# A change to a kernel

A Trainium2 kernel in raw Bass for eight cores. Each change is traced through the code before it is run; then its result is given, and at the end why.

## The inputs

From the reference program:

~~~python
kernel_name = 'mk_adj_resnorm_d1_adj_r2_348090'
_drawn_inputs = setup_inputs
def setup_inputs(seed: int=0):
    np.random.seed(seed)
    _w = jnp.asarray
    def _rec_inputs():
        import jax
        import jax.numpy as jnp
        _gk = jax.random.key(seed)
        x = -9.806e-05 + 1 * jax.random.normal(jax.random.fold_in(_gk, 1), (8192, 128), jnp.float32)
        _w = (1.0 + jnp.arange(8192, dtype=jnp.float32)) ** (-0.5)
        _w = _w / _w.mean()
        _pij = jnp.clip(0.00195312 * _w[:, None] * _w[None, :], 0.0, 1.0)
        _a = jax.random.uniform(jax.random.fold_in(_gk, 2), (8192, 8192)) < _pij
        _a = jnp.logical_or(_a, jnp.eye(8192, dtype=bool))
        _af = _a.astype(jnp.float32)
        adj = _af
        return (x, adj)
    x, adj = _rec_inputs()
    def _L0_gnn_setup():
        import jax, jax.numpy as jnp
        import numpy as np
        N, F_IN, HEADS, F_OUT = (2048, 128, 4, 32)
        DENSITY = 0.05
        key = jax.random.key(seed)
        k_x, k_adj, k_w, k_as, k_ad, k_b = jax.random.split(key, 6)
        x = jax.random.normal(k_x, (N, F_IN), dtype=jnp.float32)
        adj = (jax.random.uniform(k_adj, (N, N)) < DENSITY).astype(jnp.float32)
        adj = jnp.maximum(adj, jnp.eye(N, dtype=jnp.float32))
        weight = jax.random.normal(k_w, (HEADS * F_OUT, F_IN), dtype=jnp.float32) * 0.1
        att_src = jax.random.normal(k_as, (1, HEADS, F_OUT), dtype=jnp.float32) * 0.1
        att_dst = jax.random.normal(k_ad, (1, HEADS, F_OUT), dtype=jnp.float32) * 0.1
        bias = jax.random.normal(k_b, (HEADS * F_OUT,), dtype=jnp.float32) * 0.1
        return {'x': x, 'adj_matrix': adj, 'weight': weight, 'att_src': att_src, 'att_dst': att_dst, 'bias': bias}
    _L0_gnn_all = _L0_gnn_setup()
    _L0_gnn_in = {k: v for k, v in _L0_gnn_all.items() if k in ('weight', 'att_src', 'att_dst', 'bias')}
    del _L0_gnn_all
    return {'x': x, 'adj': adj, 'L0_gnn_weight': _L0_gnn_in['weight'], 'L0_gnn_att_src': _L0_gnn_in['att_src'], 'L0_gnn_att_dst': _L0_gnn_in['att_dst'], 'L0_gnn_bias': _L0_gnn_in['bias']}
def setup_inputs(seed=0):
    import zlib
    import numpy as np
    out = dict(_drawn_inputs(seed))
    spreads = {}
    factors = {}
    for name, (base, spread) in spreads.items():
        noise = np.random.default_rng([zlib.crc32(name.encode()), seed]).standard_normal(out[name].shape)
        drawn = base * np.exp(spread * noise) if base else spread * noise
        out[name] = jnp.asarray(drawn.astype(out[name].dtype))
    for name, factor in factors.items():
        out[name] = (out[name] * factor).astype(out[name].dtype)
    return out
~~~

## The kernel

This version passes the check below.

~~~python
from contextlib import ExitStack
import numpy as np
import concourse.bass as bass
from concourse import mybir
ALU = mybir.AluOpType
ACT = mybir.ActivationFunctionType
AX = mybir.AxisListType
F32 = mybir.dt.float32
I32 = mybir.dt.int32
F16 = mybir.dt.float16
BF16 = mybir.dt.bfloat16
F8 = mybir.dt.float8e4
P = 128
NCORES = 8
STEEP = 2.0 ** 30
FEATURE_SCALE = 2.0 ** 15
LEAK = 0.2
EPS = 1e-5
RING = 8
ROUND = 1
CHUNK = 8
PIECE = 8
VALS = 3
EARLY_STEPS = 4
HIGH_LAG = 1
LOW_LAG = 2
PART = 2
LAST_BY_TILE = 4
CUT = 2.0 ** -6
GROUPS = ((0, 1), (1, 2), (2, 4), (4, 8))
PE_ORDER = "p0 d0 z d1 s0 s1 d2 s2 d3 s3 s4 s5 s6 p1 p2 s7 p3 t b p4 p5 p6 p7".split()
ACT_ORDER = "p0 d0 d1 d2 d3 c0 p1 c1 p2 p3 c2 e0 p4 p5 e1 h0 h1 q p6 p7 c3 e2 h2 h3 e3".split()
DVE_ORDER = ("l0 l1 z l2 t0 l3 f0 f1 l4 f2 f3 l5 l6 l7 f4 f5 c0 c1 f6 t1 k0 a k1 b c2 n0 g t2 r1 n1 w0 k2 f7 m0 w1 m1 x0 m2 x1 "
             "c3 n2 r2 t3 m3 k3 r3 x2 x3 w2 w3").split()
ROW_HEADS = (3, 2, 1, 0)
EARLY_ROUNDS = 4
AHEAD = 4
LEFT_OUT = 6
EARLY_LEFT = 3
BY_POOL = (2, 3)
ACT_HEADS = (2, 3, 2, 3, 2, 3, 2, 3)
FIRST_HEADS = (2, 2, 2, 2, 2, 2, 2, 2)
def gat_resnorm(nc, xT, x_own, adj, w_nat_in, w_t_in, att_src, att_dst, bias, out):
    K, N = xT.shape
    ND = x_own.shape[0]
    HEADS, FO = att_src.shape[1], att_src.shape[2]
    HF = HEADS * FO
    EXT = HF + 2 * HEADS
    NT, DT = N // P, ND // P
    NR, NCH, NPIECE = NT // ROUND, NT // CHUNK, 2 * NT // PIECE
    V = FO + 1
    HALF = 2 * V
    SPAN = 2 * HALF
    ROW = HEADS * V
    MERGED, LAST = HEADS - 1, HEADS - 1
    SHARED = MERGED * V
    FIRST_KIND = SHARED + HALF
    SECOND_KIND = FIRST_KIND + SHARED
    SUMS = SECOND_KIND + FIRST_KIND
    BANK = 512
    PER_BANK = BANK // EXT
    NH = ND // BANK
    NPART = DT // PART
    assert K == P and HF == P and ND == CHUNK * P and HEADS == 4 and SUMS <= BANK and DT == 8 and LEFT_OUT % PART == 0
    assert NCH == 8 and HEADS * NT <= 256 and EXT <= 136
    assert RING == NCH and NT % RING == 0 and ROUND == 1 and LAST_BY_TILE <= RING
    with ExitStack() as ctx:
        def sb(name, shape, dt=F32):
            return ctx.enter_context(nc.sbuf_tensor(name, shape, dt))
        def sem(name):
            return ctx.enter_context(nc.semaphore(name))
        ps = ctx.enter_context(nc.psum_tensor("ps", [P, DT, BANK], F32))
        feat = sb("feat", [P, NT, HEADS, SPAN], F16)
        x_cols = sb("x_cols", [P, NCH, ND])
        masks = sb("masks", [P, RING, HEADS, ND], F8)
        hs = sb("hs", [P, NT, EXT])
        d_rows = sb("d_rows", [P, HEADS, ND])
        val = sb("val", [P, VALS, PIECE * HF])
        s_all = sb("s_all", [P, NT, HEADS])
        wgt = sb("wgt", [P, 2, NT, HEADS])
        wgt_n = sb("wgt_n", [P, 2, NT, HEADS])
        w_s16 = sb("w_s16", [P, HEADS], BF16)
        w_abs = sb("w_abs", [P, HF + HEADS])
        x_max = sb("x_max", [P, NCH])
        size_w = sb("size_w", [P, HEADS])
        slack_w = sb("slack_w", [P, HEADS])
        ref_s = sb("ref_s", [P, HEADS])
        d_rel = sb("d_rel", [P, DT, HEADS])
        q_own = sb("q_own", [P, DT, HEADS + 1])
        part_max = sb("part_max", [P, HEADS + 1])
        row_max = sb("row_max", [HEADS + 1, 1])
        diag_max = sb("diag_max", [HEADS + 1, HEADS + 1])
        glob = sb("glob", [P, HEADS + 1])
        head_size = sb("head_size", [P, HEADS])
        inv_size = sb("inv_size", [P, HEADS])
        ident = sb("ident", [P, P])
        ones = sb("ones", [P, P])
        head_mask = sb("head_mask", [P, HEADS])
        w_nat = sb("w_nat", [P, K])
        att = sb("att", [P, 2])
        att_cols = sb("att_cols", [P, 8])
        w_ext = sb("w_ext", [P, EXT])
        w_rep = sb("w_rep", [P, HEADS, P])
        xb = sb("xb", [P, DT, HF])
        bias_rows = sb("bias_rows", [P, HF])
        inv_den = sb("inv_den", [P, DT, HEADS])
        stats = sb("stats", [P, DT, 6])
        mean_var = sb("mean_var", [P, DT, 2])
        var_eps = sb("var_eps", [P, DT])
        rstd = sb("rstd", [P, DT])
        minus_half = sb("minus_half", [P, DT])
        minus_mean = sb("minus_mean", [P, DT])
        shift = sb("shift", [P, DT])
        a_f8 = x_cols[:, :, :].bitcast(F8).rearrange("p c (j n) -> p (c j) n", n=ND)
        a_words = a_f8.bitcast(I32)
        m_words = masks[:, :, :, :].bitcast(I32)
        x16 = x_cols[:, :, :].bitcast(BF16).rearrange("p c (n k) -> p c n k", k=2)[:, :, :, 1]
        h_of = hs[:, :, 0:HF].rearrange("p t (h f) -> p t h f", h=HEADS)
        s_of = hs[:, :, HF:HF + HEADS]
        d_of = hs[:, 0:DT, HF + HEADS:EXT]
        wgt_s = w_rep[:, :, :].rearrange("p h (a b) -> p (h a b)", a=1).rearrange("p (k t h) -> p k t h", k=2, h=HEADS)
        hs_flat = hs[:, :, :].rearrange("p t k -> p (t k)")
        both_kinds = {True: ps[:, :, 0:2 * FIRST_KIND].rearrange("p t (q c) -> p t q c", q=2),
                      False: ps[:, :, 0:2 * ROW].rearrange("p t (q c) -> p t q c", q=2)}
        y = hs_flat[:, 0:DT * HF].rearrange("p (t k) -> p t k", t=DT)
        main_rows = hs_flat[:, DT * HF:DT * (HF + FIRST_KIND)].rearrange("p (t k) -> p t k", t=DT)
        main = main_rows.rearrange("p t (h v) -> p t h v", h=HEADS + 1)
        by_level = feat[:, :, :, :].rearrange("p t h (l k v) -> p t l k h v", l=2, k=2)
        by_kind = feat[:, :, :, :].rearrange("p t h (l k v) -> p l k t h v", l=2, k=2)
        rough = ps[:, 7, 0:HEADS * NT]
        att_psum = ps[:, 7, 0:2 * HEADS]
        w_sums = ps[:, 6, 0:HF + HEADS]
        max_rows = ps[0:HEADS + 1, 6, 0:P]
        max_all = ps[:, 6, P:P + HEADS + 1]
        w_in = sem("w_in")
        w_t_there = sem("w_t_there")
        first_half_in = sem("first_half_in")
        att_in = sem("att_in")
        x_in = [sem(f"x_in{c}") for c in range(NCH)]
        own_in = sem("own_in")
        consts = sem("consts")
        w_psum = sem("w_psum")
        w_ready = sem("w_ready")
        att_ready = sem("att_ready")
        rel_ready = sem("rel_ready")
        d_rel_ready = sem("d_rel_ready")
        q_ready = sem("q_ready")
        proj_psum = sem("proj_psum")
        hs_copied = sem("hs_copied")
        d_psum = sem("d_psum")
        d_copied = sem("d_copied")
        x_maxed = sem("x_maxed")
        rough_psum = sem("rough_psum")
        s_ready = sem("s_ready")
        prep = sem("prep")
        max_psum = sem("max_psum")
        exps = sem("exps")
        wgt_ready = sem("wgt_ready")
        val_ready = sem("val_ready")
        high_done = sem("high_done")
        rest_done = sem("rest_done")
        den_done = sem("den_done")
        den_step = sem("den_step")
        den_by_pool = sem("den_by_pool")
        adj_in = [sem(f"adj_in{r}") for r in range(RING // ROUND)]
        cmp_s = sem("cmp_s")
        cmp_v = sem("cmp_v")
        wanted_done = sem("wanted_done")
        masks_ready = sem("masks_ready")
        tile_used = sem("tile_used")
        sums_done = sem("sums_done")
        epi = sem("epi")
        xb_ready = sem("xb_ready")
        mv_ready = sem("mv_ready")
        rstd_step = sem("rstd_step")
        shift_ready = sem("shift_ready")
        norm_by_scalar = sem("norm_by_scalar")
        norm_by_vector = sem("norm_by_vector")
        stored = sem("stored")
        def group_of(jt):
            return next(g for g, (first, end) in enumerate(GROUPS) if first * CHUNK <= jt < end * CHUNK)
        def act_heads(i):
            return FIRST_HEADS[i] if i < len(FIRST_HEADS) else ACT_HEADS[i % len(ACT_HEADS)]
        def by_scalar(i):
            return sum(act_heads(j) > 0 for j in range(i + 1))
        def rows_needed(h):
            return (ROW_HEADS.index(h) + 1) * NH
        def part(k):
            return slice(k * PART, (k + 1) * PART)
        def piece(n):
            return slice(n // 2 * PIECE, (n // 2 + 1) * PIECE), n % 2, val[:, n % VALS, :].rearrange(
                "p (t h f) -> p t h f", t=PIECE, h=HEADS)
        def columns(tiles, level, kind):
            first = level * HALF + kind * V
            return feat[:, tiles, :, first:first + FO]
        def pieces_at(i):
            n = i // 4 + 2
            return (n,) if i >= 8 and i % 4 == 0 and n < NPIECE else ()
        block = ctx.enter_context(nc.Block())
        @block.sync
        def _(sp):
            sp.dma_start(w_nat[:, :], w_nat_in).then_inc(w_in, 16)
            half = CHUNK * P // 2
            sp.dma_start(x_cols[:, 0, 0:half], xT[:, 0:half]).then_inc(first_half_in, 16)
            sp.dma_start(x_cols[:, 0, half:2 * half], xT[:, half:2 * half]).then_inc(x_in[0], 16)
            for c in range(1, NCH):
                sp.dma_start(x_cols[:, c, :], xT[:, c * CHUNK * P:(c + 1) * CHUNK * P]).then_inc(x_in[c], 16)
            sp.wait_ge(tile_used, NT // 2)
            sp.dma_start(xb[:, :, :], x_own.rearrange("(t p) k -> p t k", p=P)).then_inc(own_in, 16)
            sp.dma_start(bias_rows[:, :], bias.rearrange("(a n) -> a n", a=1).to_broadcast([P, HF])).then_inc(own_in, 16)
            for k in range(NPART):
                if k < NPART - 1:
                    sp.wait_ge(norm_by_scalar, k + 1)
                else:
                    sp.wait_ge(norm_by_vector, 1)
                sp.dma_start(out[k * PART * P:(k + 1) * PART * P, :].rearrange("(t p) k -> p t k", p=P),
                             y[:, part(k), :]).then_inc(stored, 16)
            sp.wait_ge(stored, 16 * NPART)
        @block.gpsimd
        def _(gp):
            gp.memset(ident[:, :], 0.0).then_inc(consts, 1)
            gp.memset(head_mask[:, :], 0.0).then_inc(consts, 1)
            gp.memset(ones[:, :], 1.0).then_inc(consts, 1)
            gp.memset(minus_half[:, :], -0.5).then_inc(consts, 1)
            gp.wait_ge(consts, 4)
            gp.affine_select(out=head_mask[:, :], in_=head_mask[:, :], compare_op=ALU.is_gt, fill=1.0,
                             base=0, pattern=[[FO, HEADS]], channel_multiplier=-1).then_inc(consts, 1)
            gp.affine_select(out=ident[:, :], in_=ident[:, :], compare_op=ALU.not_equal, fill=1.0,
                             base=0, pattern=[[-1, P]], channel_multiplier=1).then_inc(consts, 1)
            gp.wait_ge(consts, 6)
            gp.affine_select(out=head_mask[:, :], in_=head_mask[:, :], compare_op=ALU.is_gt, fill=0.0,
                             base=FO, pattern=[[FO, HEADS]], channel_multiplier=-1).then_inc(consts, 1)
            def load_edges(r):
                slot = r * ROUND % RING
                if r < RING // ROUND:
                    c = slot // (RING // 2)
                    gp.wait_ge(proj_psum, c + 1)
                    gp.wait_ge(x_maxed, c + 1)
                    gp.wait_ge(rough_psum, c + 1)
                    if r == 0:
                        gp.wait_ge(d_psum, HEADS * NH)
                    if r >= AHEAD:
                        gp.wait_ge(adj_in[r - AHEAD], 16)
                else:
                    gp.wait_ge(tile_used, (r + 1) * ROUND - RING)
                gp.dma_start(a_f8[:, slot:slot + ROUND, :],
                             adj[r * ROUND * P:(r + 1) * ROUND * P, :].rearrange("(j p) n -> p j n", p=P)
                             ).then_inc(adj_in[slot // ROUND], 16)
            for r in range(RING // ROUND):
                load_edges(r)
            def denominators(k):
                g = BY_POOL[k]
                tiles = slice(GROUPS[g][0] * CHUNK, GROUPS[g][1] * CHUNK)
                last = by_kind[:, :, :, tiles, :, FO]
                gp.wait_ge(exps, g + 1)
                for kind in range(2):
                    op = gp.tensor_scalar(wgt_s[:, kind, tiles, :], wgt[:, kind, tiles, :], FEATURE_SCALE, 1.0, ALU.mult, ALU.mult)
                op.then_inc(den_step, 1)
                gp.wait_ge(den_step, 2 * k + 1)
                for kind in range(2):
                    op = gp.tensor_copy(last[:, 0, kind, :, :], wgt_s[:, kind, tiles, :])
                op.then_inc(den_step, 1)
                gp.wait_ge(den_step, 2 * k + 2)
                for kind in range(2):
                    op = gp.tensor_tensor(last[:, 1, kind, :, :], wgt_s[:, kind, tiles, :], last[:, 0, kind, :, :], ALU.subtract)
                op.then_inc(den_by_pool, 1)
            denominators(0)
            for r in range(RING // ROUND, NR):
                if r == RING // ROUND + 4:
                    denominators(1)
                load_edges(r)
            gp.wait_ge(masks_ready, NR)
            gp.wait_ge(own_in, 32)
            gp.tensor_tensor(xb[:, :, :], xb[:, :, :],
                             bias_rows[:, :].rearrange("p (a n) -> p a n", a=1).to_broadcast([P, DT, HF]),
                             ALU.add).then_inc(xb_ready, 1)
            for k in range(NPART):
                gp.wait_ge(mv_ready, k + 1)
                gp.tensor_scalar(minus_mean[:, part(k)], mean_var[:, part(k), 0], -1.0, 1.0, ALU.mult, ALU.mult)
                gp.tensor_scalar(var_eps[:, part(k)], mean_var[:, part(k), 1], EPS, 1.0, ALU.add, ALU.mult).then_inc(rstd_step, 1)
                gp.wait_ge(rstd_step, 2 * k + 1)
                gp.tensor_tensor(rstd[:, part(k)], var_eps[:, part(k)], minus_half[:, part(k)], ALU.pow).then_inc(rstd_step, 1)
                if k < NPART - 1:
                    gp.wait_ge(rstd_step, 2 * k + 2)
                    gp.tensor_tensor(shift[:, part(k)], minus_mean[:, part(k)], rstd[:, part(k)], ALU.mult).then_inc(shift_ready, 1)
        @block.tensor
        def _(pe):
            pe.wait_ge(w_in, 16)
            pe.wait_ge(att_ready, 1)
            pe.matmul(att_psum, w_nat[:, :], att_cols[:, :], start=True, stop=True).then_inc(w_psum, 1)
            pe.wait_ge(w_t_there, 16)
            pe.wait_ge(w_ready, 1)
            def sums_of_weights(_):
                pe.wait_ge(w_ready, 4)
                pe.matmul(w_sums, ones[:, :], w_abs[:, :], start=True, stop=True).then_inc(w_psum, 1)
            def rough_terms(c):
                pe.wait_ge(x_in[c], 16)
                if c == 0:
                    pe.wait_ge(w_ready, 3)
                for t in range(CHUNK):
                    place = (c * CHUNK + t) * HEADS
                    mm = pe.matmul(rough[:, place:place + HEADS], x16[:, c, t * P:(t + 1) * P], w_s16[:, :],
                                   start=True, stop=True)
                mm.then_inc(rough_psum, 1)
            def project(c):
                if c == 0:
                    pe.wait_ge(first_half_in, 16)
                else:
                    pe.wait_ge(x_in[c], 16)
                if c == 1:
                    pe.wait_ge(d_copied, HEADS * NH)
                if c >= 2:
                    pe.wait_ge(hs_copied, c - 1)
                for t in range(CHUNK):
                    if c == 0 and t == CHUNK // 2:
                        pe.wait_ge(x_in[c], 16)
                    bank, place = 3 * (c % 2) + t // PER_BANK, t % PER_BANK * EXT
                    mm = pe.matmul(ps[:, bank, place:place + EXT], x_cols[:, c, t * P:(t + 1) * P], w_ext[:, :],
                                   start=True, stop=True)
                mm.then_inc(proj_psum, 1)
            def destination_rows(k):
                if k == 0:
                    pe.wait_ge(w_ready, 3)
                for half in range(NH):
                    n = k * NH + half
                    if n >= 3:
                        pe.wait_ge(d_copied, n - 2)
                    pe.matmul(ps[:, 3 + n % 3, :], w_rep[:, ROW_HEADS[k], :], x_cols[:, 0, half * BANK:(half + 1) * BANK],
                              start=True, stop=True).then_inc(d_psum, 1)
            def turn_largest(_):
                pe.wait_ge(prep, 2)
                pe.transpose(max_rows, part_max[:, :], ident[:, :]).then_inc(max_psum, 1)
            def spread_largest(_):
                pe.wait_ge(prep, 4)
                pe.matmul(max_all, ones[0:HEADS + 1, :], diag_max[:, :], start=True, stop=True).then_inc(max_psum, 1)
            for what in PE_ORDER:
                {"s": rough_terms, "z": sums_of_weights, "p": project, "d": destination_rows, "t": turn_largest, "b": spread_largest}[what[0]](
                    int(what[1:] or 0))
            def products(jt, t):
                slot, nodes, own = jt % RING, slice(t * P, (t + 1) * P), t < LEFT_OUT
                merged = MERGED if own else HEADS
                for h in range(merged):
                    for level in range(2):
                        pe.matmul(both_kinds[own][:, t, :, h * V:(h + 1) * V], masks[:, slot, h, nodes],
                                  feat[:, jt, h, level * HALF:(level + 1) * HALF].rearrange("p (k v) -> p k v", k=2),
                                  start=jt == 0 and h == 0 and level == 0, stop=False, skip_group_check=True)
                if own:
                    pe.matmul(ps[:, t, SHARED:FIRST_KIND], masks[:, slot, LAST, nodes], by_level[:, jt, :, 0, LAST, :],
                              start=False, stop=False, skip_group_check=True)
                    pe.matmul(ps[:, t, SECOND_KIND + SHARED:SUMS], a_f8[:, RING + slot, nodes], by_level[:, jt, :, 1, LAST, :],
                              start=False, stop=False, skip_group_check=True)
                place = SECOND_KIND if own else 2 * ROW
                for level in range(2):
                    mm = pe.matmul(ps[:, t, place:place + merged * V], a_f8[:, slot, nodes], by_level[:, jt, level, 1, 0:merged, :],
                                   start=False, stop=jt == NT - 1 and level == 1, skip_group_check=True)
                if jt == NT - 1:
                    mm.then_inc(sums_done, 1)
                elif t == DT - 1:
                    mm.then_inc(tile_used, 1)
            def tile_ready(jt):
                if jt % ROUND == 0:
                    pe.wait_ge(masks_ready, jt // ROUND + 1)
                if jt % PIECE == 0:
                    pe.wait_ge(rest_done, 2 * (jt // PIECE) + 2)
                    for g, (first, _) in enumerate(GROUPS):
                        if jt == first * CHUNK:
                            if g in BY_POOL:
                                pe.wait_ge(den_by_pool, BY_POOL.index(g) + 1)
                            else:
                                pe.wait_ge(den_done, 2 * (g + 1))
            pe.wait_ge(hs_copied, NCH)
            pe.wait_ge(prep, 5)
            for jt in range(NT - LAST_BY_TILE):
                tile_ready(jt)
                for t in range(DT):
                    products(jt, t)
            for t in range(DT):
                for jt in range(NT - LAST_BY_TILE, NT):
                    if t == 0:
                        tile_ready(jt)
                    products(jt, t)
        @block.scalar
        def _(act):
            with nc.allow_non_contiguous_dma(reason="two columns of 128 values"):
                act.dma_start(att[:, 0:1], att_src.rearrange("a h (f o) -> (a h f) o", o=1)).then_inc(att_in, 16)
                act.dma_start(att[:, 1:2], att_dst.rearrange("a h (f o) -> (a h f) o", o=1)).then_inc(att_in, 16)
            act.dma_start(w_ext[:, 0:HF], w_t_in).then_inc(w_t_there, 16)
            def compare(i):
                if i >= RING:
                    act.wait_ge(tile_used, i - RING + 1)
                act.wait_ge(s_ready, group_of(i) + 1)
                if i == 0:
                    act.wait_ge(d_copied, HEADS * NH)
                for h in range(act_heads(i)):
                    op = act.activation(masks[:, i % RING, h, :], d_rows[:, h, :], ACT.Relu,
                                        bias=s_all[:, i, h:h + 1], saturate=False)
                op.then_inc(cmp_s, 1)
            def high(n):
                tiles, kind, v = piece(n)
                act.wait_ge(val_ready, n + 1)
                act.activation(columns(tiles, 0, kind), v, ACT.Copy).then_inc(high_done, 1)
            def copy_projected(c):
                act.wait_ge(proj_psum, c + 1)
                for b, first in enumerate(range(0, CHUNK, PER_BANK)):
                    n = min(PER_BANK, CHUNK - first)
                    op = act.activation(hs[:, c * CHUNK + first:c * CHUNK + first + n, :],
                                        ps[:, 3 * (c % 2) + b, 0:n * EXT].rearrange("p (t k) -> p t k", t=n), ACT.Copy)
                op.then_inc(hs_copied, 1)
            def copy_row(k):
                for half in range(NH):
                    n = k * NH + half
                    act.wait_ge(d_psum, n + 1)
                    act.activation(d_rows[:, ROW_HEADS[k], half * BANK:(half + 1) * BANK], ps[:, 3 + n % 3, :],
                                   ACT.Copy).then_inc(d_copied, 1)
            def exponentials(g):
                tiles = slice(GROUPS[g][0] * CHUNK, GROUPS[g][1] * CHUNK)
                act.wait_ge(rel_ready, g + 1)
                act.activation(wgt[:, 0, tiles, :], s_of[:, tiles, :], ACT.Exp, scale=1.0 / STEEP)
                act.activation(wgt[:, 1, tiles, :], s_of[:, tiles, :], ACT.Exp, scale=LEAK / STEEP).then_inc(exps, 1)
            def own_exponentials(_):
                act.wait_ge(d_rel_ready, 1)
                act.activation(q_own[:, :, 0:HEADS], d_rel[:, :, :], ACT.Exp, scale=(1.0 - LEAK) / STEEP)
                act.activation(q_own[:, :, HEADS], d_rel[:, :, LAST], ACT.Exp, scale=(1.0 - LEAK) / STEEP).then_inc(q_ready, 1)
            act.preload_act_table(ACT.Exp)
            for what in ACT_ORDER:
                {"p": copy_projected, "d": copy_row,
                 "e": exponentials, "q": own_exponentials, "h": high, "c": compare}[what[0]](int(what[1:] or 0))
            for i in range(EARLY_STEPS, NT):
                compare(i)
                for n in pieces_at(i - HIGH_LAG):
                    high(n)
            for k in range(NPART - 1):
                act.wait_ge(shift_ready, k + 1)
                for t in range(part(k).start, part(k).stop):
                    op = act.activation(y[:, t, :], y[:, t, :], ACT.Identity, bias=shift[:, t:t + 1], scale=rstd[:, t:t + 1])
                op.then_inc(norm_by_scalar, 1)
        @block.vector
        def _(dve):
            dve.wait_ge(att_in, 32)
            dve.wait_ge(consts, 7)
            dve.tensor_scalar(att_cols[:, 0:HEADS], head_mask[:, :], att[:, 0:1], STEEP, ALU.mult, ALU.mult)
            dve.tensor_scalar(att_cols[:, HEADS:8], head_mask[:, :], att[:, 1:2], STEEP, ALU.mult, ALU.mult).then_inc(att_ready, 1)
            dve.wait_ge(w_psum, 1)
            dve.tensor_copy(w_ext[:, HF:EXT], att_psum).then_inc(w_ready, 1)
            dve.tensor_copy(w_s16[:, :], att_psum[:, 0:HEADS]).then_inc(w_ready, 1)
            dve.tensor_copy(w_rep[:, :, :], att_psum[:, HEADS:8].rearrange("p (h o) -> p h o", o=1)
                            .to_broadcast([P, HEADS, P])).then_inc(w_ready, 1)
            dve.wait_ge(w_t_there, 16)
            dve.wait_ge(w_ready, 1)
            dve.tensor_reduce(w_abs[:, :], w_ext[:, 0:HF + HEADS].rearrange("p (k o) -> p k o", o=1), AX.X, ALU.max,
                              apply_absolute_value=True).then_inc(w_ready, 1)
            def sizes(_):
                dve.wait_ge(w_psum, 2)
                dve.tensor_reduce(size_w[:, :], w_sums[:, 0:HF].rearrange("p (h f) -> p h f", h=HEADS), AX.X, ALU.max)
                dve.tensor_scalar(slack_w[:, :], w_sums[:, HF:HF + HEADS], CUT, None, ALU.mult).then_inc(w_ready, 1)
            rows_there = set()
            def comparison(i, h):
                if h not in rows_there:
                    dve.wait_ge(d_copied, rows_needed(h))
                    rows_there.add(h)
                return dve.tensor_scalar(masks[:, i % RING, h, :], d_rows[:, h, :],
                                         s_all[:, i, h:h + 1], 0.0, ALU.add, ALU.is_gt, saturate=False)
            early = set()
            def compare_last_head(i):
                dve.wait_ge(s_ready, group_of(i) + 1)
                comparison(i, HEADS - 1)
                early.add(i)
            def compare(i):
                if i >= RING:
                    dve.wait_ge(tile_used, i - RING + 1)
                dve.wait_ge(s_ready, group_of(i) + 1)
                for h in range(act_heads(i), HEADS - (i in early)):
                    op = comparison(i, h)
                op.then_inc(cmp_v, 1)
            def keep_edges(r):
                first = r * ROUND
                slots = slice(first % RING, first % RING + ROUND)
                dve.wait_ge(cmp_v, first + ROUND)
                dve.wait_ge(cmp_s, by_scalar(first + ROUND - 1))
                dve.wait_ge(adj_in[first % RING // ROUND], 16 * (first // RING + 1))
                edges = a_words[:, slots, :].rearrange("p j (a w) -> p j a w", a=1).to_broadcast([P, ROUND, HEADS, ND // 4])
                dve.tensor_tensor(m_words[:, slots, :, :], m_words[:, slots, :, :], edges,
                                  ALU.bitwise_and).then_inc(wanted_done, 1)
            def keep_left_out(r):
                first = r * ROUND
                slots = slice(first % RING, first % RING + ROUND)
                if r == 0:
                    dve.wait_ge(proj_psum, 4)
                    dve.wait_ge(rough_psum, 4)
                dve.wait_ge(wanted_done, r + 1)
                words = slice(0, LEFT_OUT * P // 4)
                dve.tensor_tensor(a_words[:, slice(RING + slots.start, RING + slots.stop), words], a_words[:, slots, words],
                                  m_words[:, slots, LAST, words], ALU.bitwise_xor).then_inc(masks_ready, 1)
            def multiply(n):
                tiles, kind, v = piece(n)
                if n >= VALS:
                    dve.wait_ge(rest_done, n - VALS + 1)
                dve.tensor_tensor(v, h_of[:, tiles, :, :],
                                  wgt_n[:, kind, tiles, :].rearrange("p t (h o) -> p t h o", o=1)
                                  .to_broadcast([P, PIECE, HEADS, FO]), ALU.mult).then_inc(val_ready, 1)
            def low(n):
                tiles, kind, v = piece(n)
                dve.wait_ge(high_done, n + 1)
                dve.tensor_tensor(columns(tiles, 1, kind), v, columns(tiles, 0, kind), ALU.subtract).then_inc(rest_done, 1)
            def terms(g):
                tiles = slice(GROUPS[g][0] * CHUNK, GROUPS[g][1] * CHUNK)
                dve.wait_ge(hs_copied, GROUPS[g][1])
                dve.tensor_copy(s_all[:, tiles, :], s_of[:, tiles, :]).then_inc(s_ready, 1)
            def relative(g):
                n = (GROUPS[g][1] - GROUPS[g][0]) * CHUNK
                tiles = slice(GROUPS[g][0] * CHUNK, GROUPS[g][1] * CHUNK)
                dve.wait_ge(s_ready, g + 1)
                dve.tensor_tensor(s_of[:, tiles, :], s_all[:, tiles, :],
                                  ref_s[:, :].rearrange("p (a h) -> p a h", a=1).to_broadcast([P, n, HEADS]),
                                  ALU.subtract).then_inc(rel_ready, 1)
            def weights(g):
                n = (GROUPS[g][1] - GROUPS[g][0]) * CHUNK
                tiles = slice(GROUPS[g][0] * CHUNK, GROUPS[g][1] * CHUNK)
                last = by_kind[:, :, :, tiles, :, FO]
                dve.wait_ge(exps, g + 1)
                for kind in range(2):
                    op = dve.scalar_tensor_tensor(out=wgt_n[:, kind, tiles, :], in0=wgt[:, kind, tiles, :],
                                                  scalar=FEATURE_SCALE,
                                                  in1=inv_size[:, :].rearrange("p (a h) -> p a h", a=1)
                                                  .to_broadcast([P, n, HEADS]), op0=ALU.mult, op1=ALU.mult)
                op.then_inc(wgt_ready, 1)
                if g in BY_POOL:
                    dve.wait_ge(wgt_ready, g + 1)
                    return
                for kind in range(2):
                    op = dve.tensor_scalar(last[:, 0, kind, :, :], wgt[:, kind, tiles, :], FEATURE_SCALE, None, ALU.mult)
                op.then_inc(den_done, 1)
                dve.wait_ge(den_done, 2 * g + 1)
                for kind in range(2):
                    op = dve.scalar_tensor_tensor(out=last[:, 1, kind, :, :], in0=wgt[:, kind, tiles, :],
                                                  scalar=FEATURE_SCALE, in1=last[:, 0, kind, :, :],
                                                  op0=ALU.mult, op1=ALU.subtract)
                op.then_inc(den_done, 1)
                dve.wait_ge(wgt_ready, g + 1)
            def largest(c):
                if c == 0:
                    dve.wait_ge(first_half_in, 16)
                dve.wait_ge(x_in[c], 16)
                dve.tensor_reduce(x_max[:, c:c + 1], x_cols[:, c, :], AX.X, ALU.max,
                                  apply_absolute_value=True).then_inc(x_maxed, 1)
            def maxima(_):
                dve.wait_ge(rough_psum, NCH)
                dve.tensor_reduce(part_max[:, 0:HEADS], rough.rearrange("p (t h) -> p h t", h=HEADS), AX.X,
                                  ALU.max).then_inc(prep, 1)
                dve.wait_ge(x_maxed, NCH)
                dve.tensor_reduce(part_max[:, HEADS:HEADS + 1], x_max[:, :], AX.X, ALU.max).then_inc(prep, 1)
            def maxima_of_all(_):
                dve.wait_ge(max_psum, 1)
                dve.tensor_reduce(row_max[:, :], max_rows, AX.X, ALU.max).then_inc(prep, 1)
                dve.wait_ge(prep, 3)
                dve.tensor_scalar(diag_max[:, :], ident[0:HEADS + 1, 0:HEADS + 1], row_max[:, 0:1], None,
                                  ALU.mult).then_inc(prep, 1)
            def references(_):
                dve.wait_ge(max_psum, 2)
                dve.tensor_copy(glob[:, :], max_all).then_inc(prep, 1)
                dve.wait_ge(prep, 5)
                dve.wait_ge(w_ready, 5)
                dve.scalar_tensor_tensor(out=ref_s[:, :], in0=slack_w[:, :], scalar=glob[:, HEADS:HEADS + 1],
                                         in1=glob[:, 0:HEADS], op0=ALU.mult, op1=ALU.add).then_inc(prep, 1)
                dve.tensor_scalar(head_size[:, :], size_w[:, :], glob[:, HEADS:HEADS + 1], 1e-30, ALU.mult,
                                  ALU.max).then_inc(prep, 1)
                dve.wait_ge(prep, 7)
                relative(0)
                dve.reciprocal(inv_size[:, :], head_size[:, :]).then_inc(prep, 1)
                dve.tensor_tensor(d_rel[:, :, :], d_of, ref_s[:, :].rearrange("p (a h) -> p a h", a=1)
                                  .to_broadcast([P, DT, HEADS]), ALU.add).then_inc(d_rel_ready, 1)
                dve.wait_ge(prep, 8)
            for what in DVE_ORDER:
                {"t": terms, "r": relative, "w": weights, "m": multiply, "x": low, "c": compare, "k": keep_edges, "n": keep_left_out,
                 "l": largest, "z": sizes, "f": compare_last_head, "a": maxima, "b": maxima_of_all, "g": references}[what[0]](int(what[1:] or 0))
            EPI = 8
            def attention(k):
                tiles = part(k)
                dve.wait_ge(sums_done, tiles.stop)
                if k == 0:
                    dve.wait_ge(q_ready, 1)
                own = tiles.start < LEFT_OUT
                n = HEADS + own
                first = both_kinds[own][:, tiles, 0, :].rearrange("p t (h v) -> p t h v", h=n)
                dve.tensor_tensor(main[:, tiles, 0:n, :], first,
                                  q_own[:, tiles, 0:n].rearrange("p t (h o) -> p t h o", o=1)
                                  .to_broadcast([P, PART, n, V]), ALU.mult).then_inc(epi, 1)
                place = SECOND_KIND if own else 2 * ROW
                dve.wait_ge(epi, k * EPI + 1)
                dve.tensor_tensor(main_rows[:, tiles, 0:n * V], main_rows[:, tiles, 0:n * V], ps[:, tiles, place:place + n * V],
                                  ALU.add).then_inc(epi, 1)
                place, columns = (FIRST_KIND, SHARED) if own else (ROW, ROW)
                dve.wait_ge(epi, k * EPI + 2)
                if own:
                    dve.tensor_tensor(main[:, tiles, LAST, :], main[:, tiles, LAST, :], main[:, tiles, HEADS, :], ALU.add)
                dve.tensor_tensor(main_rows[:, tiles, 0:columns], main_rows[:, tiles, 0:columns],
                                  ps[:, tiles, place:place + columns], ALU.subtract).then_inc(epi, 1)
                dve.wait_ge(epi, k * EPI + 3)
                dve.reciprocal(inv_den[:, tiles, :], main[:, tiles, 0:HEADS, FO]).then_inc(epi, 1)
                dve.wait_ge(epi, k * EPI + 4)
                dve.tensor_tensor(inv_den[:, tiles, :], inv_den[:, tiles, :],
                                  head_size[:, :].rearrange("p (a h) -> p a h", a=1).to_broadcast([P, PART, HEADS]),
                                  ALU.mult).then_inc(epi, 1)
                dve.wait_ge(epi, k * EPI + 5)
                dve.tensor_tensor(y[:, tiles, :].rearrange("p t (h f) -> p t h f", h=HEADS),
                                  main[:, tiles, 0:HEADS, 0:FO],
                                  inv_den[:, tiles, :].rearrange("p t (h o) -> p t h o", o=1)
                                  .to_broadcast([P, PART, HEADS, FO]), ALU.mult).then_inc(epi, 1)
            def residual_stats(k):
                tiles = part(k)
                if k == 0:
                    dve.wait_ge(xb_ready, 1)
                dve.wait_ge(epi, k * EPI + 6)
                dve.tensor_tensor(y[:, tiles, :], y[:, tiles, :], xb[:, tiles, :], ALU.add).then_inc(epi, 1)
                dve.wait_ge(epi, k * EPI + 7)
                for t in range(tiles.start, tiles.stop):
                    op = dve.bn_stats(stats[:, t, :], y[:, t, :])
                op.then_inc(epi, 1)
                dve.wait_ge(epi, k * EPI + 8)
                for t in range(tiles.start, tiles.stop):
                    op = dve.bn_aggr(mean_var[:, t, :], stats[:, t, :])
                op.then_inc(mv_ready, 1)
            def normalise_last():
                dve.wait_ge(rstd_step, 2 * NPART)
                for t in range(part(NPART - 1).start, part(NPART - 1).stop):
                    op = dve.tensor_scalar(y[:, t, :], y[:, t, :], mean_var[:, t, 0:1], rstd[:, t:t + 1],
                                           ALU.subtract, ALU.mult)
                op.then_inc(norm_by_vector, 1)
            for i in range(EARLY_STEPS, NT):
                compare(i)
                if i - 2 >= EARLY_LEFT:
                    keep_left_out(i - 2)
                if i > EARLY_ROUNDS:
                    keep_edges(i - 1)
                for n in pieces_at(i - LOW_LAG):
                    low(n)
                for n in pieces_at(i):
                    multiply(n)
            keep_edges(NT - 1)
            keep_left_out(NT - 2)
            keep_left_out(NT - 1)
            for k in range(NPART):
                attention(k)
                residual_stats(k)
            normalise_last()
def kernel(x, adj, L0_gnn_weight, L0_gnn_att_src, L0_gnn_att_dst, L0_gnn_bias):
    import concourse.bacc as bacc
    from concourse.bass_utils import run_bass_kernel_spmd
    x, adj, weight = np.asarray(x), np.asarray(adj), np.asarray(L0_gnn_weight)
    rows = x.shape[0] // NCORES
    shared = {"in_w_nat": weight, "in_w_t": np.ascontiguousarray(weight.T), "in_att_src": np.asarray(L0_gnn_att_src),
              "in_att_dst": np.asarray(L0_gnn_att_dst), "in_bias": np.asarray(L0_gnn_bias)}
    in_maps = []
    for core in range(NCORES):
        own = slice(core * rows, (core + 1) * rows)
        x_c = np.roll(x, -core * rows, axis=0)
        in_maps.append({"in_xT": np.ascontiguousarray(x_c.T), "in_x_own": np.ascontiguousarray(x[own]),
                        "in_adj": np.roll(np.ascontiguousarray(adj[:, own]), -core * rows, axis=0), **shared})
    nc = bacc.Bacc("TRN2", target_bir_lowering=False, num_devices=NCORES)
    names = ["xT", "x_own", "adj", "w_nat", "w_t", "att_src", "att_dst", "bias"]
    args = [nc.dram_tensor("in_" + n, in_maps[0]["in_" + n].shape, mybir.dt.from_np(in_maps[0]["in_" + n].dtype), kind="ExternalInput").ap()
            for n in names]
    out = nc.dram_tensor("out_rows", (rows, x.shape[1]), F32, kind="ExternalOutput").ap()
    gat_resnorm(nc, *args, out)
    r = run_bass_kernel_spmd(nc, in_maps, core_ids=list(range(NCORES)))
    return np.concatenate([r.results[core]["out_rows"] for core in range(NCORES)], axis=0)
~~~

## The check

Each version is built for the chip and then run in the instruction-level simulator with its race detector on. The run must end, and the outputs must be finite and agree with the reference within bounds. A version can fail by a data race, a semaphore race, a deadlock, NaN or inf, wrong values, a read of memory that it has not written, or a refusal by the build. The simulator fills memory that was never written with NaN and refuses most reads of bytes that still belong to an earlier tile.

## Change 1, to the kernel above

~~~diff
--- before.py
+++ after.py
@@ -28,10 +28,10 @@
 LAST_BY_TILE = 4
 CUT = 2.0 ** -6
 GROUPS = ((0, 1), (1, 2), (2, 4), (4, 8))
-PE_ORDER = "p0 d0 z d1 s0 s1 d2 s2 d3 s3 s4 s5 s6 p1 p2 s7 p3 t b p4 p5 p6 p7".split()
-ACT_ORDER = "p0 d0 d1 d2 d3 c0 p1 c1 p2 p3 c2 e0 p4 p5 e1 h0 h1 q p6 p7 c3 e2 h2 h3 e3".split()
-DVE_ORDER = ("l0 l1 z l2 t0 l3 f0 f1 l4 f2 f3 l5 l6 l7 f4 f5 c0 c1 f6 t1 k0 a k1 b c2 n0 g t2 r1 n1 w0 k2 f7 m0 w1 m1 x0 m2 x1 "
-             "c3 n2 r2 t3 m3 k3 r3 x2 x3 w2 w3").split()
+PE_ORDER = "p0 s0 d0 z s1 d1 s2 s3 d2 s4 d3 s5 s6 s7 p1 t b p2 p3 p4 p5 p6 p7".split()
+ACT_ORDER = "p0 d0 d1 d2 d3 c0 p1 c1 p2 e0 c2 p3 e1 p4 h0 p5 h1 p6 p7 c3 e2 h2 e3 q h3".split()
+DVE_ORDER = ("l0 l1 l2 z l3 t0 l4 f0 l5 c0 c1 l6 l7 f1 a f2 b c2 t1 g f3 f4 r1 k0 f5 k1 w0 f6 n0 m0 m1 t2 n1 c3 x0 k2 r2 w1 x1 n2 "
+             "t3 f7 m2 k3 r3 m3 w2 w3 x2 x3").split()
 ROW_HEADS = (3, 2, 1, 0)
 EARLY_ROUNDS = 4
 AHEAD = 4
@@ -39,7 +39,7 @@
 EARLY_LEFT = 3
 BY_POOL = (2, 3)
 ACT_HEADS = (2, 3, 2, 3, 2, 3, 2, 3)
-FIRST_HEADS = (2, 2, 2, 2, 2, 2, 2, 2)
+FIRST_HEADS = (2, 3, 2, 2, 2, 2, 2, 2)
 def gat_resnorm(nc, xT, x_own, adj, w_nat_in, w_t_in, att_src, att_dst, bias, out):
     K, N = xT.shape
     ND = x_own.shape[0]
@@ -171,6 +171,8 @@
         sums_done = sem("sums_done")
         epi = sem("epi")
         xb_ready = sem("xb_ready")
+        residual_done = sem("residual_done")
+        stats_done = sem("stats_done")
         mv_ready = sem("mv_ready")
         rstd_step = sem("rstd_step")
         shift_ready = sem("shift_ready")
@@ -274,15 +276,27 @@
             gp.tensor_tensor(xb[:, :, :], xb[:, :, :],
                              bias_rows[:, :].rearrange("p (a n) -> p a n", a=1).to_broadcast([P, DT, HF]),
                              ALU.add).then_inc(xb_ready, 1)
-            for k in range(NPART):
+            def residual(k):
+                gp.wait_ge(epi, (k + 1) * 6)
+                gp.tensor_tensor(y[:, part(k), :], y[:, part(k), :], xb[:, part(k), :], ALU.add).then_inc(residual_done, 1)
+            def power(k):
                 gp.wait_ge(mv_ready, k + 1)
-                gp.tensor_scalar(minus_mean[:, part(k)], mean_var[:, part(k), 0], -1.0, 1.0, ALU.mult, ALU.mult)
                 gp.tensor_scalar(var_eps[:, part(k)], mean_var[:, part(k), 1], EPS, 1.0, ALU.add, ALU.mult).then_inc(rstd_step, 1)
+                if k < NPART - 1:
+                    gp.tensor_scalar(minus_mean[:, part(k)], mean_var[:, part(k), 0], -1.0, 1.0, ALU.mult, ALU.mult)
                 gp.wait_ge(rstd_step, 2 * k + 1)
                 gp.tensor_tensor(rstd[:, part(k)], var_eps[:, part(k)], minus_half[:, part(k)], ALU.pow).then_inc(rstd_step, 1)
                 if k < NPART - 1:
                     gp.wait_ge(rstd_step, 2 * k + 2)
                     gp.tensor_tensor(shift[:, part(k)], minus_mean[:, part(k)], rstd[:, part(k)], ALU.mult).then_inc(shift_ready, 1)
+            gp.wait_ge(xb_ready, 1)
+            residual(0)
+            residual(1)
+            power(0)
+            residual(2)
+            power(1)
+            power(2)
+            power(3)
         @block.tensor
         def _(pe):
             pe.wait_ge(w_in, 16)
@@ -573,7 +587,7 @@
             for what in DVE_ORDER:
                 {"t": terms, "r": relative, "w": weights, "m": multiply, "x": low, "c": compare, "k": keep_edges, "n": keep_left_out,
                  "l": largest, "z": sizes, "f": compare_last_head, "a": maxima, "b": maxima_of_all, "g": references}[what[0]](int(what[1:] or 0))
-            EPI = 8
+            EPI = 6
             def attention(k):
                 tiles = part(k)
                 dve.wait_ge(sums_done, tiles.stop)
@@ -606,17 +620,18 @@
                                   main[:, tiles, 0:HEADS, 0:FO],
                                   inv_den[:, tiles, :].rearrange("p t (h o) -> p t h o", o=1)
                                   .to_broadcast([P, PART, HEADS, FO]), ALU.mult).then_inc(epi, 1)
-            def residual_stats(k):
+            def residual_last():
+                tiles = part(NPART - 1)
+                dve.wait_ge(epi, NPART * EPI)
+                dve.wait_ge(xb_ready, 1)
+                dve.tensor_tensor(y[:, tiles, :], y[:, tiles, :], xb[:, tiles, :], ALU.add).then_inc(residual_done, 1)
+            def moments(k):
                 tiles = part(k)
-                if k == 0:
-                    dve.wait_ge(xb_ready, 1)
-                dve.wait_ge(epi, k * EPI + 6)
-                dve.tensor_tensor(y[:, tiles, :], y[:, tiles, :], xb[:, tiles, :], ALU.add).then_inc(epi, 1)
-                dve.wait_ge(epi, k * EPI + 7)
+                dve.wait_ge(residual_done, k + 1)
                 for t in range(tiles.start, tiles.stop):
                     op = dve.bn_stats(stats[:, t, :], y[:, t, :])
-                op.then_inc(epi, 1)
-                dve.wait_ge(epi, k * EPI + 8)
+                op.then_inc(stats_done, 1)
+                dve.wait_ge(stats_done, k + 1)
                 for t in range(tiles.start, tiles.stop):
                     op = dve.bn_aggr(mean_var[:, t, :], stats[:, t, :])
                 op.then_inc(mv_ready, 1)
@@ -640,8 +655,13 @@
             keep_left_out(NT - 2)
             keep_left_out(NT - 1)
             for k in range(NPART):
+                if k >= 2:
+                    moments(k - 2)
+                if k == NPART - 1:
+                    moments(k - 1)
                 attention(k)
-                residual_stats(k)
+            residual_last()
+            moments(NPART - 1)
             normalise_last()
 def kernel(x, adj, L0_gnn_weight, L0_gnn_att_src, L0_gnn_att_dst, L0_gnn_bias):
     import concourse.bacc as bacc
~~~

### Trace

1. Hunks in order.
 - The three order strings change. They drive PSUM banks 0-7, `hs`, `masks`, `x_cols`/`a_f8` and the early semaphores.
 - `FIRST_HEADS[1]` goes from 2 to 3, which decides who writes `masks[:, 1, 2, :]`.
 - Two semaphores are added: `residual_done` and `stats_done`.
 - GpSimd gets `residual(k)` for k=0..2 and `power(k)`. `minus_mean` moves behind `var_eps` and is dropped for k=3.
 - `EPI` goes from 8 to 6.
 - `residual_stats` splits into `residual_last` and `moments`, and the tail loop interleaves them.

2. Banks in the new PE order. EXT=136 and PER_BANK=3, so `project(c)` uses banks 0-2 for even c and 3-5 for odd c. Destination rows use bank 3+n%3, rough terms bank 7, `w_sums` and the maxima bank 6. s0 now precedes d0. Bank 7 still holds `att_psum`, which three VectorE copies read. `if c == 0: pe.wait_ge(w_ready, 3)` sits in `rough_terms`, so all three reads have ended. s0 reads both halves of chunk 0: p0 waited on `first_half_in` and s0 waits on `x_in[0]`. Closed.

3. Destination rows. n=0,1,2 take banks 3,4,5; n=3 waits `d_copied` 1; n=7 waits 5. p1 writes banks 3-5 after `pe.wait_ge(d_copied, HEADS * NH)`, that is 8. ScalarE reaches 8 before its c0, so c0 cannot hold that back. p2 and p3 wait `hs_copied` 1 and 2. In bank 6, t waits `prep` 2, which VectorE raises in `a`, after z read `w_sums`; b waits `prep` 4, after `max_rows` was read. No bank is shared in time.

4. Can the three orders block each other?
 - VectorE z needs `w_psum` 2. PE z follows p0, s0, d0, none of which needs z.
 - t0 needs `hs_copied` 1, ScalarE's first item.
 - c0 needs `d_copied` 4.
 - `a` needs `rough_psum` 8. PE s7 lies behind d3, whose n=7 needs `d_copied` 5, which ScalarE gives without VectorE.
 - b and g need `max_psum` 1 and 2. PE p1 before them needs only `d_copied` 8.
 - t1 needs `hs_copied` 2. ScalarE p1 follows c0, which needs `s_ready` 1 from t0.

5. The middle stretch.
 - ScalarE e0 waits `rel_ready` 1 (inside g), and g needs nothing past ScalarE p1.
 - e1 waits 2, from r1, which stands before k0.
 - k1 needs `cmp_s` 2, from ScalarE c1, before e0.
 - w0 needs `exps` 1.
 - n0 needs `proj_psum` 4. PE p3 needs `hs_copied` 2.
 - h0 needs m0, which comes after n0.
 - t2 needs `hs_copied` 4, reached before e1.
 - x0 needs h0, k2 needs `cmp_s` 3 (ScalarE c2), w1 needs e1, x1 needs h1.
 - t3 needs ScalarE p7, which comes before e2.
 - k3 needs `cmp_s` 4, from c3, before e2.
 - ScalarE e2 needs r2, h2 needs m2, e3 needs r3. h3 needs m3, before w2. w3 needs `exps` 4, and e3 is before q and h3. x3 needs h3.
 No cycle appears.

6. Edge loads. `load_edges(0)` overwrites chunk 0 after `proj_psum` 1, `x_maxed` 1, `rough_psum` 1 and `d_psum` 8; r=4..7 need 2, 2, 2 for chunk 1. All s, p and l items remain in index order, so the counts mean the same chunks. n0 writes slot 8, in chunk 2; `proj_psum` 4 and `rough_psum` 4 cover the PE readers, and l2 and l3 are earlier VectorE work behind later awaited VectorE increments such as `prep` 3. The pool's `wgt_s` aliases `w_rep`, whose last reader is covered by `d_psum` 8.

7. Slot 1 is the odd place. `act_heads(1)` is 3, and c1 now stands before f1. At c1, `1 in early` is false, so `range(3, 4 - 0)` gives h=3 alone. One `op` exists and `cmp_v` rises by one. ScalarE writes heads 0-2, so every head is covered. Had f1 come first, the range would be empty and `op` undefined; the order avoids that.

8. f1 then runs `comparison(1, 3)` again and writes identical values to the same bytes, after c1's increment. Can keep_edges(1) AND the slot and then be overwritten? k1 comes later in the queue. Can k1 read before f1 lands? `cmp_v` 2 is met by c1 and says nothing of f1. But b, after f1, waits `prep` 3, raised by a VectorE reduce issued after f1. The Trainium skill states the VectorE queue is strict FIFO and that the next operation does not normally start until the pipe empties, so that increment follows f1's completion. ScalarE's own comparisons touch other heads.

9. c1 against f1 is a write after write on one engine, with l6 and l7 between and no wait on c1's increment. The values are equal, and two intervening reductions separate two full drains. The warned hazard in the VectorE page concerns reads of fresh results, not this. The bytes are right; only a detector stricter than the engine's order could object.

10. Other early heads: f0, f2, f3 precede c0, c2, c3; f4-f7 precede the loop that starts at i=4. Each compare there covers h=2 with two ScalarE heads, so `cmp_v` stays at one per tile.

11. `EPI`. `attention(k)` raises `epi` six times: product, add, subtract, reciprocal, scale, `y`. Waits are 6k+1..6k+5. GpSimd's `gp.wait_ge(epi, (k + 1) * 6)` is 6, 12, 18 and `residual_last` waits 24. These match.

12. Tail order. VectorE: attention 0, 1; moments 0; attention 2; moments 1, 2; attention 3; residual_last; moments 3. GpSimd: residual 0, 1 (`epi` 12); power 0 (`mv_ready` 1 from moments 0); residual 2 (`epi` 18); power 1, 2, 3. moments(2) needs `residual_done` 3, which needs residual(2), attention(2) and moments(0), all ahead of it. No cycle.

13. Two engines raise `residual_done`. Could VectorE's increment stand in for GpSimd's third? VectorE passes `wait_ge(residual_done, 3)` in moments(2) before `residual_last` issues, so the fourth is always its own. Waits of 1, 2, 3 can be met only by GpSimd.

14. Operands. GpSimd's residual add is fp32, all in SBUF; `xb` is covered by `gp.wait_ge(xb_ready, 1)`, and by `dve.wait_ge(xb_ready, 1)` on VectorE. `y` parts are disjoint from `main` (offset DT*HF), so VectorE's attention(2) does not touch bytes under residual(1).

15. `minus_mean` after `var_eps`: `shift` waits `rstd_step` 2k+2, raised by the pow behind `minus_mean`. Each Q7 core works in order and the increment needs all eight, so `minus_mean` has landed. For k=3 nothing reads it: `normalise_last` uses `mean_var`, behind `rstd_step` 8, which follows `mv_ready` 4. `stats_done` k+1 guards bn_aggr. ScalarE's normalisation follows `shift_ready`, hence moments(k), hence the residual write.

16. Weighing: orders, banks, counts and values hold. The riskiest access is f1's repeated write of `masks[:, 1, 3, :]`; toward k1 it is closed by `dve.wait_ge(prep, 3)` in `maxima_of_all`, and toward c1 by in-order VectorE execution. The forecast is a pass, with a small remaining chance of a race report there.

Verdict before the run: it passes the check (chance of passing: 80 in 100).

### Result

The version failed with a data race.

~~~text
RaceCondition: Single-core race (core 0)
WRITE(masks) without proper synchronization with prior op WRITE(masks) which is DVE instruction #18, but this WRITE is only synchronized with DVE instructions through #13.
Prior Instruction I-6095 : DVE TensorScalarPtr wait:S[s_ready]>=1 out=[dt.float8e4@masks_set+7168:[[32768, 128], [1, 1024]]] in=[dt.float32@d_rows_set+3072:[[4096, 128], [1, 1024]], dt.float32@s_all_set+7:[[256, 128], [1, 1]], 0] op0=AluOpType.add reverse0=False op1=AluOpType.is_gt reverse1=False apply_transpose=False is_tensor_scalar_addr=False is_scalar_tensor_tensor=False is_tensor_tensor_scan=False negate_second_output=False  update:S[cmp_v]++1
Current Instruction I-6101 : DVE TensorScalarPtr wait:S[s_ready]>=1 out=[dt.float8e4@masks_set+7168:[[32768, 128], [1, 1024]]] in=[dt.float32@d_rows_set+3072:[[4096, 128], [1, 1024]], dt.float32@s_all_set+7:[[256, 128], [1, 1]], 0] op0=AluOpType.add reverse0=False op1=AluOpType.is_gt reverse1=False apply_transpose=False is_tensor_scalar_addr=False is_scalar_tensor_tensor=False is_tensor_tensor_scan=False negate_second_output=False 
~~~

## Trying a fix

Steps 7 to 9 found it: I-6095 is c1's head 3 compare, the one that raises `cmp_v`, and I-6101 is f1's repeat on `masks` slot 1, ordered only through #13, not #18. c1 must be the sole writer, so `f1` leaves `DVE_ORDER`; putting it first would empty the range.

~~~diff
--- before.py
+++ after.py
@@ -31,5 +31,5 @@
 PE_ORDER = "p0 s0 d0 z s1 d1 s2 s3 d2 s4 d3 s5 s6 s7 p1 t b p2 p3 p4 p5 p6 p7".split()
 ACT_ORDER = "p0 d0 d1 d2 d3 c0 p1 c1 p2 e0 c2 p3 e1 p4 h0 p5 h1 p6 p7 c3 e2 h2 e3 q h3".split()
-DVE_ORDER = ("l0 l1 l2 z l3 t0 l4 f0 l5 c0 c1 l6 l7 f1 a f2 b c2 t1 g f3 f4 r1 k0 f5 k1 w0 f6 n0 m0 m1 t2 n1 c3 x0 k2 r2 w1 x1 n2 "
+DVE_ORDER = ("l0 l1 l2 z l3 t0 l4 f0 l5 c0 c1 l6 l7 a f2 b c2 t1 g f3 f4 r1 k0 f5 k1 w0 f6 n0 m0 m1 t2 n1 c3 x0 k2 r2 w1 x1 n2 "
              "t3 f7 m2 k3 r3 m3 w2 w3 x2 x3").split()
 ROW_HEADS = (3, 2, 1, 0)
~~~

VectorE then writes head 3 of slot 1 once, in c1, and `keep_edges(1)` waits for `cmp_v` 2, which covers it. ScalarE supplies heads 0 to 2. f1 raised no semaphore and no other item reads `early` for tile 1, so every count stays; f0 has already waited for row 3. The remaining risk is a later fault in the reordered tail that the first report hid; the waits there appear complete, so a pass is likely. Chance of passing: 90 in 100.

The patched version passed the check.

The run confirms that the repeated write in `f1` was the whole failure and that the reordered tail hid no second one; the patched version was not run on a chip. It cures the fault with no added order and gives up only a redundant comparison. The forecast's "no other item reads `early` for tile 1" is inexact: `c1` tests it. A `cmp_v` wait of 2 before `f1` could serve instead.

## Why change 1 failed

The deciding rule comes from the message: queue order does not synchronise two VectorE writes of the same bytes; an awaited increment or an explicit drain must cover the first. Before the change `c1` wrote head 2 and `f1` head 3. On a chip only the checker objects, by skill page and code (not run): VectorE is strict FIFO, both writes carry identical values, and `f1` precedes the reductions that feed the `prep` 3 wait, passed before `k1`.

The trace in hindsight. Step 9 met the exact pair and closed it wrongly: "no wait on c1's increment. The values are equal, and two intervening reductions separate two full drains." It named a stricter detector as the one thing that could object, but the check runs with the detector on, so the chip argument could not settle the forecast. What was needed was an awaited VectorE increment between `c1` and `f1`; the wait on `cmp_v` stands only in `keep_edges`, and `k0` comes after `f1`.

The Trainium skill's page on VectorE also warns that the drain is a start-to-start gap, not a data-visibility fence; step 9 set this aside as concerning reads only. Step 16 repeated the error with "toward c1 by in-order VectorE execution". Step 8's argument toward `k1` holds, by `prep` 3.

To carry over. When a reordered schedule makes two VectorE instructions write the same bytes, find the awaited increment or explicit drain that covers the first before the second; equal values and queue order do not satisfy this detector. Recompute which heads each `compare` and `compare_last_head` writes whenever the order string or the head split changes.
